# A change to a kernel

A Trainium2 kernel in raw Bass for eight cores. Each change is traced through the code before it is run; then its result is given, and at the end why.

## The inputs

From the reference program:

~~~python
kernel_name = 'mk_flamingo_gated_d4_seqx_r8_6dfb48'
~~~

The reference program's inputs, by name, type and shape, before any split over the cores:

~~~text
x: float32 [4, 512, 128]
ctx_1024: float32 [4, 77, 128]
mask_Bx1xSxS2_if1: int32 [4, 1, 512, 77]
mask_BxS2_bk0: bool [4, 77]
g_xattn: float32 [4]
g_ffn: float32 [4]
L0_xattn_qkv_w: float32 [384, 128]
L0_xattn_qkv_b: float32 [384]
L0_xattn_sa_out_w: float32 [128, 128]
L0_xattn_sa_out_b: float32 [128]
L0_xattn_in_proj_w: float32 [384, 128]
L0_xattn_in_proj_b: float32 [384]
L0_xattn_mha_out_w: float32 [128, 128]
L0_xattn_mha_out_b: float32 [128]
L0_xattn_lin1_w: float32 [512, 128]
L0_xattn_lin1_b: float32 [512]
L0_xattn_lin2_w: float32 [128, 512]
L0_xattn_lin2_b: float32 [128]
L0_xattn_ln1_g: float32 [128]
L0_xattn_ln1_b: float32 [128]
L0_xattn_ln2_g: float32 [128]
L0_xattn_ln2_b: float32 [128]
L0_xattn_ln3_g: float32 [128]
L0_xattn_ln3_b: float32 [128]
L0_ffn_gate_w: float32 [16, 128]
L0_ffn_gate_b: float32 [16]
L0_ffn_We1: float32 [16, 128, 64]
L0_ffn_be1: float32 [16, 64]
L0_ffn_We2: float32 [16, 64, 128]
L0_ffn_be2: float32 [16, 128]
L0_ffn_We3: float32 [16, 128, 64]
L0_ffn_be3: float32 [16, 64]
L0_ffn_ws1: float32 [128, 128]
L0_ffn_bs1: float32 [128]
L0_ffn_ws2: float32 [128, 128]
L0_ffn_bs2: float32 [128]
L0_ffn_ws3: float32 [128, 128]
L0_ffn_bs3: float32 [128]
L1_xattn_Wv: float32 [8, 8]
L1_xattn_Wk: float32 [8, 8]
L1_xattn_Wq: float32 [8, 8]
L1_xattn_Wo: float32 [128, 128]
L1_xattn_bo: float32 [128]
L1_ffn_gate_w: float32 [8, 128]
L1_ffn_gate_b: float32 [8]
L1_ffn_W1: float32 [8, 128, 512]
L1_ffn_b1: float32 [8, 512]
L1_ffn_W2: float32 [8, 512, 128]
L1_ffn_b2: float32 [8, 128]
L2_xattn_ln_x_w: float32 [128]
L2_xattn_ln_x_b: float32 [128]
L2_xattn_ln_l_w: float32 [128]
L2_xattn_ln_l_b: float32 [128]
L2_xattn_Wq: float32 [128, 512]
L2_xattn_Wkv: float32 [128, 1024]
L2_xattn_q_scale: float32 [64]
L2_xattn_k_scale: float32 [64]
L2_xattn_Wo: float32 [512, 128]
L2_xattn_ln_o_w: float32 [128]
L2_xattn_ln_o_b: float32 [128]
L2_ffn_gate_w: float32 [8, 128]
L2_ffn_expert_bias: float32 [8]
L2_ffn_w1: float32 [8, 128, 352]
L2_ffn_w2: float32 [8, 352, 128]
L2_ffn_w3: float32 [8, 128, 352]
L3_xattn_Wq1: float32 [128, 128]
L3_xattn_Wk1: float32 [128, 128]
L3_xattn_Wv1: float32 [128, 128]
L3_xattn_Wq2: float32 [128, 128]
L3_xattn_Wk2: float32 [128, 128]
L3_xattn_Wv2: float32 [128, 128]
L3_xattn_fc1_w: float32 [128, 128]
L3_xattn_fc1_b: float32 [128]
L3_xattn_fc2_w: float32 [128, 128]
L3_xattn_fc2_b: float32 [128]
L3_xattn_ln1_g: float32 [128]
L3_xattn_ln1_b: float32 [128]
L3_xattn_ln2_g: float32 [128]
L3_xattn_ln2_b: float32 [128]
L3_xattn_ln3_g: float32 [128]
L3_xattn_ln3_b: float32 [128]
L3_ffn_W_fc: float32 [512, 128]
L3_ffn_b_fc: float32 [512]
L3_ffn_A_fc: float32 [16, 128]
L3_ffn_B_fc: float32 [512, 16]
L3_ffn_W_proj: float32 [128, 512]
L3_ffn_b_proj: float32 [128]
L3_ffn_A_proj: float32 [16, 512]
L3_ffn_B_proj: float32 [128, 16]
~~~

## The kernel

This version passes the check below. Parts that the changes do not touch are left out, as marked.

~~~python
from contextlib import ExitStack
import concourse.bass as bass
from concourse import mybir
F32 = mybir.dt.float32
I32 = mybir.dt.int32
U8 = mybir.dt.uint8
U16 = mybir.dt.uint16
BF16 = mybir.dt.bfloat16
ALU = mybir.AluOpType
ACT = mybir.ActivationFunctionType
AX = mybir.AxisListType
P = 128
B, T, S2 = 4, 512, 77
NT = T // P
HALF = T // 2
CORES = 8
J = 2
OWN, OTHER = 0, 1
# ... lines 19 to 39 left out
PAIR_NORMS = ["l0_in", "l0_1", "l0_2", "l0_3", "l0_moe", "l1_in", "l1_moe"]
OWN_NORMS = ["l2_lat", "l2_out", "l2_moe", "l3_in", "l3_1"]
HALF_NORMS = ["l3_2", "l3_3", "l3_ffn"]
def starts(widths):
    out, at = {}, 0
# ... lines 45 to 49 left out
class Order:
    def __init__(self, *pair, own=()):
        self.pair, self.own = list(pair), list(own)
    def __call__(self, name, j=J - 1):
        if name in self.pair:
            return self.pair.index(name) * J + j + 1
        return len(self.pair) * J + self.own.index(name) + 1
# ... lines 57 to 59 left out
    def tag(self, ins):
        ins.then_inc(self.s, 1)
        self.n += 1
# ... lines 63 to 65 left out
    def link(self, ins):
        self.tag(ins)
        self.settle()
def flamingo_kernel(nc, x, ctx_t, ctx_k, attn_mask, key_mask, earlier, half, gates, blocks, cols, rows, consts, picks, own_values,
                    gate16, be2, l1_gate, l2_gate, We1, We2, We3, W1, W2, w1, w2, w3, A_fc, B_fc, A_proj, B_proj, out):
    with ExitStack() as ctx:
# ... lines 72 to 80 left out
        psum = ctx.enter_context(nc.psum_tensor("psum", [P, 8, 512], F32))
        def bank(j, k):
            return psum[:, 4 * j + k, :]
# ... lines 84 to 87 left out
        picks_sb = sb("picks_sb", [P, P + 8 + 8 * P], U16)
# ... lines 89 to 103 left out
        own_values_sb = sb("own_values_sb", [P, 2, 5 * P], U16)
# ... lines 105 to 108 left out
        def blk(name):
            return blocks_sb[:, BLOCKS.index(name), :]
        def col(name):
            i = COLS.index(name)
            return cols_sb[:, i:i + 1]
# ... lines 114 to 124 left out
        FA = [sb(f"FA{j}", [P, T]) for j in range(J)]
        FB = [sb(f"FB{j}", [P, T]) for j in range(J)]
        FC = [sb(f"FC{j}", [P, T]) for j in range(J)]
# ... lines 128 to 136 left out
        def take(n, rows_=P):
            a = arena[0:rows_, used[0]:used[0] + n]
            used[0] += n
            assert used[0] <= 15104, used[0]
            return a
# ... lines 142 to 149 left out
        loaded_l0 = sem("loaded_l0")
# ... lines 151 to 159 left out
        ROUNDS = [(0, 1), (B - 1, B - 2)]
# ... lines 161 to 164 left out
        def setup_pe(pe):
# ... lines 166 to 168 left out
            nc.tensor.matmul(psum[:, 1, 0:P], blk("l1_k"), blk("l1_q"), start=True, stop=True).then_inc(fold_prod, 1)
# ... lines 170 to 175 left out
        def setup_dve(dve):
            dve.wait_ge(loaded, 16 * len(FIRST_LOADS))
            nc.vector.tensor_tensor(qk_scale[:, :], col("l2_qs"), col("l2_ks"), ALU.mult).then_inc(setup_most, 1)
# ... lines 179 to 181 left out
            nc.vector.tensor_copy(blk("l1_q"), psum[:, 1, 0:P]).then_inc(folded, 1)
# ... lines 183 to 185 left out
            nc.vector.tensor_tensor(gated_bias[:, 1:2], col("l1_bo"), tg_sb[:, 1:2], ALU.mult).then_inc(folded, 1)
# ... lines 187 to 195 left out
        def stages_of(r):
            LAST = r == len(ROUNDS) - 1
            def rsem(name):
                return sem(f"{name}_{r}")
            norm_in = rsem("norm_in")
            norm_var = rsem("norm_var")
            norm_rstd = rsem("norm_rstd")
            norm_xn = rsem("norm_xn")
            norm_out = rsem("norm_out")
            norm_T = rsem("norm_T")
# ... lines 206 to 246 left out
            def dve_norm_stats(dve, ch, name, j):
                n = norm_tiles(name)
                dve.wait_ge(norm_in, norm(name, j))
                for t in range(n):
                    ch.tag(nc.vector.bn_stats(stats[j][:, t, :], norm_bank(name, j, 3)[:, t * P:(t + 1) * P]))
                ch.settle()
                for t in range(n):
                    ch.tag(nc.vector.bn_aggr(mv[j][:, t, :], stats[j][:, t, :]))
                ch.settle()
                if name == "l2_lat":
                    ins = nc.vector.tensor_scalar(var[j][:, 0:n], mv[j][:, 0:n, 1], 1.0 + EPS, EPS * EPS,
                                                  ALU.mult, ALU.add)
                else:
                    ins = nc.vector.tensor_scalar(var[j][:, 0:n], mv[j][:, 0:n, 1], EPS, None, ALU.add)
                ins.then_inc(norm_var, 1)
            def dve_norm_scale(dve, name, j):
                dve.wait_ge(norm_rstd, norm(name, j))
                for t in range(norm_tiles(name)):
                    nc.vector.tensor_scalar(XN[j][:, t, :], norm_bank(name, j, 3)[:, t * P:(t + 1) * P],
                                            mv[j][:, t, 0:1], rstd[j][:, t:t + 1],
                                            ALU.subtract, ALU.mult).then_inc(norm_xn, 1)
# ... lines 268 to 272 left out
            def pool_norm(pool, name, lanes=None):
                n = norm_tiles(name)
                for j in lanes or lanes_of(name):
                    pool.wait_ge(norm_var, norm(name, j))
                    nc.gpsimd.tensor_tensor(rstd[j][:, 0:n], var[j][:, 0:n], minus_half[:, 0:n], ALU.pow)\
                        .then_inc(norm_rstd, 1)
            def act_norm(act, name, buf, g=None, b=None, lanes=None):
                for j in lanes or lanes_of(name):
                    act.wait_ge(norm_out, norm(name, j))
                    dst = buf[j][:, :] if name in PAIR_NORMS else buf[OWN][:, tokens(j)]
                    src = norm_bank(name, j, 2)
                    if g is None:
                        ins = nc.scalar.activation(dst, src, ACT.Identity)
                    else:
                        ins = nc.scalar.activation(dst, src, ACT.Identity, bias=col(b), scale=col(g))
                    ins.then_inc(norm_T, 1)
            def first_max(ch, src, oh, mx, first, n, t):
                wide = [P, t, n]
                ch.link(nc.vector.tensor_reduce(mx, src, AX.X, ALU.max))
                ch.link(nc.vector.tensor_tensor(oh, src, mx.unsqueeze(2).to_broadcast(wide), ALU.is_equal))
                ch.link(nc.vector.tensor_tensor(oh, oh, first.unsqueeze(1).to_broadcast(wide), ALU.mult))
                ch.link(nc.vector.tensor_reduce(mx, oh, AX.X, ALU.max))
                ch.link(nc.vector.tensor_tensor(oh, oh, mx.unsqueeze(2).to_broadcast(wide), ALU.is_equal))
# ... lines 296 to 303 stand in the diff
            ctx_flat_made = rsem("ctx_flat_made")
            att_padded = rsem("att_padded")
            HU = 8
            FLAT = HU * S2
            CHUNKS = -(-FLAT // P)
            GROUP = 32
            UNITS_OF = {"l0": 2, "l1": 4}
            HEAD_DIM = {"l0": 16, "l1": 8}
            att_units = {"l0": [(j, t, 0) for j in range(J) for t in range(NT)],
                         "l1": [(j, 2 * tp + s, h) for j in range(J) for tp in range(NT // 2) for h in range(2)
                                for s in range(2)]}
# ... lines 315 to 326 stand in the diff
            k_heads = [take(2 * HU * S2) for _ in range(J)]
            ctx_flat = [take(CHUNKS * P) for _ in range(J)]
            v_flat = [take(CHUNKS * P).rearrange("p (c f) -> p c f", f=P) for _ in range(J)]
            mask_in = [FC[j][:, 0:NT * S2].bitcast(I32) for j in range(J)]
            blocked = [sb(f"blocked{j}", [P, NT * S2], BF16)[:, :] for j in range(J)]
            def flat_values(j):
                return psum[:, 4 * j:4 * j + 2, :].rearrange("p b n -> p (b n)")[:, 4 * P - P:4 * P + 4 * P]
            def pe_keys_values(j, keys, values):
                nc.tensor.matmul(bank(j, 0)[:, 0:S2], keys, ctxT[j][:, :], start=True, stop=True)
                for c in range(CHUNKS):
                    last = nc.tensor.matmul(flat_values(j)[:, c * P:(c + 1) * P], ctx_flat[j][:, c * P:(c + 1) * P],
                                            values, start=True, stop=True)
                return last
            def dve_own_values(j, layer):
                own = own_values_sb[:, ("l0", "l1").index(layer), :].bitcast(BF16)
                return nc.vector.tensor_tensor(v_flat[j].rearrange("p c f -> p (c f)"), flat_values(j), own, ALU.mult)
            def group_parts(layer, group):
# ... lines 344 to 351 stand in the diff
                return psum[:, 4:6, :].rearrange("p b n -> p (b n)")[:, 0:CHUNKS * P]
            def by_head(w):
# ... lines 354 to 379 stand in the diff
                        last = nc.tensor.transpose(turned_chunks()[:, c * P:(c + 1) * P],
                                                   weights[u % RING][:, c * P:(c + 1) * P], ident)
                    last.then_inc(att_turned, 1)
                def outputs_of(b):
                    j, t, _ = units[ub * b]
                    pe.wait_ge(att_moved, base + ub * (b + 1))
                    parts_of = [group_parts(layer, g) for g in range(P // GROUP)]
                    for i in range(max(len(chunks) for _, chunks in parts_of)):
                        for g, (half, chunks) in enumerate(parts_of):
                            if i < len(chunks):
                                rows_ = slice(g * GROUP, (g + 1) * GROUP)
                                w = weights_t[(b * ub // 2 + half) % 4]
                                last = nc.tensor.matmul(psum[rows_, 6 + j, t * P:(t + 2) * P],
                                                        v_flat[j][:, chunks[i], rows_], w[:, chunks[i], :],
# ... lines 394 to 416 stand in the diff
                if second_norm:
                    second_norm()
                for n in range(1, RING - 1):
                    exps(n)
                for n in range(len(units)):
                    u, g, s = base + n, n // 2, n % 2
                    if n + RING - 1 < len(units):
                        exps(n + RING - 1)
                    act.wait_ge(att_turned, u + 1)
                    if g >= 4:
                        act.wait_ge(att_pv, base + 2 * (g - 4) + 2)
                    nc.scalar.activation(weights_t[g % 4][:, :, s * P:(s + 1) * P],
                                         turned_chunks().rearrange("p (c q) -> p c q", q=P), ACT.Copy).then_inc(att_moved, 1)
                    if n in meanwhile:
# ... lines 431 to 482 stand in the diff
                for j in range(J):
                    pe_norm_in(pe, "l0_in", j, XT[j][:, :], 0 if r == 0 else None)
                if r == 0:
                    setup_pe(pe)
                    pe_keep_warm(bank(1, 2), 4)
                    setup_spread_pe(pe)
                    pe.wait_ge(setup_most, 3)
                for j in range(J):
                    pe_norm_out(pe, "l0_in", j)
                pe.wait_ge(folded, 1)
                for j in range(J):
                    pe.wait_ge(norm_T, norm("l0_in", j))
                    nc.tensor.matmul(bank(j, 3), blk("l0_v"), FA[j][:, :], start=True, stop=True).then_inc(l0_prod, 1)
                for j in range(J):
                    pe.wait_ge(l0_dve, l0_d("r1", j))
                    pe_norm_in(pe, "l0_1", j, FC[j][:, :], warm=2)
                pe.wait_ge(ctx_flat_made, J)
                pe.wait_ge(loaded_l0, 16 * len(L0_LOADS))
                for j in range(J):
                    pe_keys_values(j, blk("l0_k"), blk("l0_mv")).then_inc(l0_prod, 1)
                for j in range(J):
                    pe_norm_out(pe, "l0_1", j)
                for j in range(J):
                    pe.wait_ge(norm_T, norm("l0_1", j))
                    nc.tensor.matmul(bank(j, 3), blk("l0_q"), FA[j][:, :], start=True, stop=True).then_inc(l0_prod, 1)
                pe.wait_ge(l0_act, l0_a("q", 0))
# ... lines 509 to 515 stand in the diff
                    pe_norm_in(pe, "l0_2", j, FB[j][:, :])
                for j in range(J):
                    pe_norm_out(pe, "l0_2", j)
                for j in range(J):
                    pe.wait_ge(norm_T, norm("l0_2", j))
                    for c in range(4):
                        last = nc.tensor.matmul(bank(j, c), blk(f"l0_up{c}"), FA[j][:, :], start=True, stop=True)
                    last.then_inc(l0_prod, 1)
                for j in range(J):
                    pe.wait_ge(l0_act, l0_a("up", j))
# ... lines 526 to 529 left out
                for j in range(J):
                    pe.wait_ge(l0_dve, l0_d("r3", j))
                    pe_norm_in(pe, "l0_3", j, FB[j][:, :])
                for j in range(J):
                    pe_norm_out(pe, "l0_3", j)
            def l0_attn_act(act):
                act_norm(act, "l0_in", FA)
                for j in range(J):
                    act.wait_ge(l0_prod, l0_p("kv", j))
                    nc.scalar.activation(k_feat[j], bank(j, 0)[:, 0:S2], ACT.Identity, bias=col("l0_bk"))\
                        .then_inc(l0_act, 1)
                act_norm(act, "l0_1", FA, "ln1_g", "ln1_b")
                for j in range(J):
# ... lines 543 to 551 stand in the diff
                    for c in range(4):
                        last = nc.scalar.activation(hidden[j][:, c * T:(c + 1) * T], bank(j, c), ACT.Relu,
                                                    bias=col(f"l0_bup{c}"))
                    last.then_inc(l0_act, 1)
                act_norm(act, "l0_3", FA, "ln3_g", "ln3_b")
            def l0_attn_dve(dve, ch):
                for j in range(J):
                    dve_norm_stats(dve, ch, "l0_in", j)
                if r == 0:
# ... lines 561 to 569 left out
                for j in range(J):
                    dve.wait_ge(l0_prod, l0_p("sa", j))
                    nc.vector.scalar_tensor_tensor(FC[j][:, :], bank(j, 3), col("l0_bo"), FA[j][:, :],
                                                   ALU.add, ALU.add).then_inc(l0_dve, 1)
                dve_norm(dve, ch, "l0_1")
                def keys_values(j):
                    dve.wait_ge(l0_act, l0_a("k", j))
                    ch.tag(dve_own_values(j, "l0"))
                    nc.vector.tensor_tensor(k_heads[j][:, 0:HU * S2].rearrange("p (h s) -> p h s", s=S2),
                                            k_feat[j].unsqueeze(1).to_broadcast([P, HU, S2]),
# ... lines 580 to 588 stand in the diff
                for j in range(J):
                    dve.wait_ge(l0_prod, l0_p("down", j))
                    nc.vector.scalar_tensor_tensor(FB[j][:, :], bank(j, 0), col("l0_bdown"), FA[j][:, :],
                                                   ALU.add, ALU.add).then_inc(l0_dve, 1)
                dve_norm(dve, ch, "l0_3")
                for j in range(J):
                    dve.wait_ge(norm_T, norm("l0_3", j))
                    nc.vector.scalar_tensor_tensor(XT[j][:, :], FA[j][:, :], tg_sb[:, 0:1], XT[j][:, :],
                                                   ALU.mult, ALU.add).then_inc(x_new, 1)
            def l0_attn_pool(pool):
                pool_norm(pool, "l0_in")
                pool.wait_ge(ctx_in, 16 * 2 * J * (r + 1))
                for j in range(J):
                    nc.gpsimd.memset(ctx_flat[j][:, FLAT:], 0.0)
                    nc.gpsimd.tensor_copy(by_head(ctx_flat[j][:, 0:FLAT]),
                                          ctxT[j][:, :].unsqueeze(1).to_broadcast([P, HU, S2])).then_inc(ctx_flat_made, 1)
# ... lines 605 to 608 left out
            route_e = rsem("route_e")
            route_x = rsem("route_x")
# ... lines 611 to 630 left out
            def route_centre(ch, name, logits, n, js=PAIR):
# ... lines 632 to 636 left out
                for j, s in zip(js, src):
                    nc.vector.tensor_tensor(logit[j][:, :, 0:n], s, route_max[j].unsqueeze(2).to_broadcast(wide),
                                            ALU.subtract).then_inc(route_e, 1)
# ... lines 640 to 693 left out
            PAIRS = 8
            l0m_prod = rsem("l0m_prod")
            l0m_p = Order("gate", "turn", "y")
            l0m_route = rsem("l0m_route")
            l0m_ct = rsem("l0m_ct")
            l0m_early = rsem("l0m_early")
            l0m_pair = rsem("l0m_pair")
            l0m_mid = rsem("l0m_mid")
            l0m_front = rsem("l0m_front")
            l0m_silu = rsem("l0m_silu")
            l0m_hid = rsem("l0m_hid")
            l0m_back = rsem("l0m_back")
            l0m_units = [(p, j) for p in range(PAIRS) for j in range(J)]
            l0m_ahead = l0m_units[:L0_EARLY] + [(PAIRS, j) for j in range(J)]
            def l0_moe_pe(pe):
# ... lines 709 to 714 left out
                for j in range(J):
                    pe.wait_ge(norm_T, norm("l0_moe", j))
                    pe_logits(pe, bank(j, 2), FA[j], gate16_sb[:, :], 16).then_inc(l0m_prod, 1)
# ... lines 718 to 724 left out
                for v, (p, j) in enumerate(l0m_ahead):
                    if v == L0_EARLY:
                        for i in range(J):
                            pe.wait_ge(l0m_route, i + 1)
                            pe_turn_combine(pe, bank(i, 2), i, 16).then_inc(l0m_prod, 1)
# ... lines 730 to 732 left out
                for j in range(J):
                    pe.wait_ge(l0m_mid, len(l0m_ahead) - J + j + 1)
                    nc.tensor.matmul(bank(j, 3), blk("l0_s2"), m0_hid[j], start=True, stop=False).then_inc(l0m_back, 1)
# ... lines 736 to 756 left out
                pe_keys_values(0, blk("l1_q"), blk("l1_v")).then_inc(l1_prod, 1)
                back(len(l0m_units) - 1)
            def l0_moe_act(act):
                act_norm(act, "l0_moe", FA)
                route_exp(act, "l0", 16)
                for v, (p, j) in enumerate(l0m_ahead):
                    if v == L0_EARLY:
                        for i in range(J):
                            act.wait_ge(l0m_prod, l0m_p("turn", i))
                            nc.scalar.activation(combine_f[i], turned(bank(i, 2), 16), ACT.Copy)
                            nc.scalar.activation(combine_t[i], turned(bank(i, 2), 16), ACT.Copy).then_inc(l0m_ct, 1)
# ... lines 768 to 771 left out
                    nc.scalar.activation(m0_lin[j], bank(j, 1), ACT.Identity,
                                         bias=col(f"be3_{p}" if p < PAIRS else "bs3")).then_inc(l0m_pair, 1)
                for u, (p, j) in enumerate(l0m_units):
                    if u >= L0_EARLY:
                        act.wait_ge(l0m_front, u + 1)
                        act.wait_ge(l0m_hid, u - J + 1)
                        nc.scalar.activation(m0_gate[j], bank(j, 0), ACT.Silu, bias=col(f"be1_{p}")).then_inc(l0m_silu, 1)
            def l0_moe_dve(dve, ch):
# ... lines 780 to 802 left out
                for u, (p, j) in enumerate(l0m_units):
# ... lines 804 to 815 left out
                    nc.vector.tensor_tensor(m0_hid[j], bank(j, 2), mid, ALU.mult).then_inc(l0m_hid, 1)
                for j in range(J):
                    dve.wait_ge(l0m_back, len(l0m_units) + j + 1)
                    nc.vector.scalar_tensor_tensor(XT[j][:, :], bank(j, 3), tg_sb[:, 4:5], XT[j][:, :],
                                                   ALU.mult, ALU.add).then_inc(x_new, 1)
            def l0_moe_pool(pool):
                pool_norm(pool, "l0_moe")
                for v, (p, j) in enumerate(l0m_ahead):
                    pool.wait_ge(l0m_pair, v + 1)
                    dst = m0_early[v] if p < PAIRS else m0_hid[j]
                    nc.gpsimd.tensor_tensor(dst, m0_gate[j], m0_lin[j], ALU.mult).then_inc(l0m_mid, 1)
# ... lines 827 to 833 stand in the diff
                return eng.tensor_tensor(k_heads[j].rearrange("p (h s) -> p h s", s=S2),
                                         k_feat[j].unsqueeze(1).to_broadcast([P, 16, S2]),
                                         const("heads8").unsqueeze(2).to_broadcast([P, 16, S2]), ALU.mult)
# ... lines 837 to 847 stand in the diff
                                               ALU.mult, ALU.add).then_inc(x_new, 1)
            def l1_attn_pe(pe):
                for j in range(J):
                    pe.wait_ge(x_new, x_blk("l0_moe", j))
                    pe_norm_in(pe, "l1_in", j, XT[j][:, :], warm=12)
                    if j == 0:
                        pe_keys_values(1, blk("l1_q"), blk("l1_v")).then_inc(l1_prod, 1)
                def normed(j):
# ... lines 856 to 858 left out
                    pe.wait_ge(norm_T, norm("l1_in", j))
                    pe.wait_ge(l1_dve, j + 1)
                def second_batch():
                    normed(1)
                    pe.wait_ge(l1_keys, 1)
                normed(0)
                if not LAST:
                    att_pe(pe, "l1", FA, second_batch)
                    for j in range(J):
                        l1_out_pe(pe, j)
                    return
# ... lines 870 to 890 stand in the diff
                def values(j):
                    dve_norm_scale(dve, "l1_in", j)
                    dve.wait_ge(l1_act, l1_a("k", j))
                    return dve_own_values(j, "l1")
                ch.tag(values(0))
                l1_head_keys(nc.vector, 0).then_inc(l1_dve, 1)
                def second_batch():
                    values(1).then_inc(l1_dve, 1)
# ... lines 899 to 906 stand in the diff
            def l1_attn_pool(pool):
# ... lines 908 to 914 stand in the diff
            l1m_p = Order("gate", own=("count", "turn"))
            l1m_route = rsem("l1m_route")
            logits_kept[r] = l1m_route
            l1m_r = Order("logits", own=("chosen", "combine"))
            l1m_ct = sem("l1m_ct")
            l1m_front = sem("l1m_front")
            l1m_act = sem("l1m_act")
            l1m_back = sem("l1m_back")
# ... lines 923 to 930 left out
            before = sb("before", [P, 2, NT + 1, E8])
# ... lines 932 to 944 left out
            def l1_gate_pe(pe):
# ... lines 946 to 951 left out
                for j in PAIR:
                    pe.wait_ge(norm_T, norm("l1_moe", j))
                    pe_logits(pe, route_bank(j), FA[j], l1_gate_sb[:, :], E8).then_inc(l1m_prod, 1)
# ... lines 955 to 958 left out
            def l1_moe_pe(pe):
                pe.wait_ge(loaded_later, 16 * len(LATER_LOADS))
                pe.wait_ge(norm_T, norm("l1_moe", OWN))
                pe_logits(pe, psum[:, 6, :], FA[OWN], l1_gate_sb[:, :], E8).then_inc(l1m_prod, 1)
# ... lines 963 to 997 left out
                pe.wait_ge(x_new, x_blk("l1_attn", OTHER))
# ... lines 999 to 1002 left out
                pe.wait_ge(norm_T, norm("l1_moe", OTHER))
                pe_logits(pe, route_bank(OTHER), FA[OTHER], l1_gate_sb[:, :], E8).then_inc(l1m_prod, 1)
# ... lines 1005 to 1025 left out
            def l1_moe_act(act):
                for e in range(E8):
# ... lines 1028 to 1030 left out
                    for c in range(4):
                        last = nc.scalar.activation(m1_hid[e % 2][:, c * T:(c + 1) * T], psum[:, c, :], ACT.Relu,
                                                    bias=col(f"l1_b1_{e}_{c}"))
# ... lines 1034 to 1038 left out
                    if e == 2:
                        act.wait_ge(route_e, route("l1"))
# ... lines 1041 to 1045 left out
                    if 1 <= e <= EARLY:
                        act.wait_ge(l1m_back, e)
                        nc.scalar.activation(m1_out[e - 1], psum[:, 6 + (e - 1) % 2, :], ACT.Identity,
                                             bias=col(f"l1_b2_{e - 1}")).then_inc(l1m_early, 1)
                    if e == 1:
                        act_norm(act, "l1_moe", FA, lanes=(OTHER,))
            def l1_keep_logits(dve, j, dst_bank):
                dve.wait_ge(l1m_prod, l1m_p("gate", j))
                at = ROUNDS[r][j] * NT
# ... lines 1055 to 1061 left out
            def l1_moe_dve(dve, ch):
# ... lines 1063 to 1073 left out
                nc.vector.tensor_tensor(l, l, m.unsqueeze(2).to_broadcast(wide), ALU.subtract).then_inc(route_e, 1)
                dve.wait_ge(route_x, route("l1"))
# ... lines 1076 to 1082 left out
                dve.sem_inc(l1m_route, 1)
# ... lines 1084 to 1107 left out
                for e in range(E8):
# ... lines 1109 to 1114 left out
                    dst = FB[j][:, :] if e == 0 else m1_part[e % 2]
# ... lines 1116 to 1141 left out
            EXPS = 6
# ... lines 1143 to 1200 left out
            def l2_attn_pe(pe):
                j = OWN
                for h in range(2):
                    pe.wait_ge(x_new, x_blk("l1_moe", h))
# ... lines 1205 to 1255 left out
                def scores(m):
                    p, kc = m // KC, m % KC
                    if kc == 0 and p >= 1:
                        pe.wait_ge(l2_qt, p + 1)
                    for e in range(2):
                        if m >= 2:
                            pe.wait_ge(l2_e, 2 * (m - 2) + e + 1)
                        else:
                            pe.wait_ge(l2_qt, 2 * m + e + 1)
                        r = slice(HD * e, HD * e + HD)
                        nc.tensor.matmul(psum[0:key_rows(kc), 2 * (m % 2) + e, :], k_t[r, p, key_cols(kc)], q_t[r, p, :],
                                         start=True, stop=True).then_inc(l2_s, 1)
# ... lines 1268 to 1315 left out
            def l2_attn_act(act):
                j = OWN
                act.wait_ge(cn_out, 1)
                nc.scalar.activation(kv_ctx[:, :], psum[:, 5, 0:S2], ACT.Identity, bias=col("l2_xb"),
                                     scale=col("l2_xg")).then_inc(cn_T, 1)
# ... lines 1321 to 1349 left out
                for n in range(2 * STEPS):
# ... lines 1351 to 1353 left out
                    if n >= EXPS:
                        before = n - EXPS
                        act.wait_ge(l2_o, before + 1)
                        act.wait_ge(l2_added, added(before // (2 * KC), before // 2 % KC, before % 2))
# ... lines 1358 to 1360 left out
                    nc.scalar.activation(p_t[n % EXPS][0:k, :], psum[0:k, n % 4, :], ACT.Exp,
                                         bias=shift[:, :] if kc < 4 else shift_ctx[:, :],
                                         scale=k_inv[0:k, kc, h:h + 1]).then_inc(l2_e, 1)
                for h in range(2):
                    act.wait_ge(l2_y, h + 1)
                    nc.scalar.activation(FA[j][:, tokens(h)], projected(h), ACT.Copy).then_inc(l2_yT, 1)
# ... lines 1367 to 1376 left out
            def context_norm_end(dve):
                dve.wait_ge(cn_rstd, 1)
                nc.vector.tensor_scalar(ctx_tok[:, :], ctx_tok[:, :], ctx_mv[:, 0:1], ctx_rstd[:, :],
                                        ALU.subtract, ALU.mult).then_inc(cn_xn, 1)
            def l2_attn_dve(dve, ch):
                j = OWN
                dve_norm(dve, ch, "l2_lat")
                for t in range(NT):
                    dve.wait_ge(l2_qsq, t + 1)
                    nc.vector.tensor_reduce(q_len[:, t, :], q_sq[t % 2].rearrange("p (h d) -> p h d", d=HD),
                                            AX.X, ALU.add).then_inc(l2_qred, 1)
# ... lines 1388 to 1405 left out
                nc.vector.reciprocal(k_inv[0:S2, 4, :], k_inv[0:S2, 4, :]).then_inc(l2_kscale, 1)
# ... lines 1407 to 1519 left out
            def l2_moe_pe(pe):
# ... lines 1521 to 1527 left out
                pe_logits(pe, psum[:, 4, :], FA[j], l2_gate_sb[:, :], E8).then_inc(l2m_prod, 1)
# ... lines 1529 to 1538 left out
                def front(n):
# ... lines 1540 to 1545 left out
                    at = slice(c * P, c * P + m)
# ... lines 1547 to 1570 left out
            def l2_moe_act(act):
# ... lines 1572 to 1576 left out
                nc.scalar.activation(combine_t[j][0:3 * E8, :], turned(psum[:, 5, :], E8), ACT.Copy).then_inc(l2m_ct, 1)
# ... lines 1578 to 1583 left out
            def l2_moe_dve(dve, ch):
# ... lines 1585 to 1594 left out
                def scale_input(e):
# ... lines 1596 to 1598 left out
                    nc.vector.tensor_tensor(m2_x[e % 2], psum[:, 4 + e % 2, :], FA[j][:, :], ALU.mult).then_inc(l2m_x, 1)
# ... lines 1600 to 1667 left out
            def l3_attn_pe(pe):
# ... lines 1669 to 1690 left out
                def scores(t):
                    if t >= 2:
                        pe.wait_ge(s3_exp, t - 1)
                    k = (t + 1) * P
                    dst, identity = psum[:, t % 2, :], picks_sb[:, 0:P].bitcast(BF16)
                    nc.tensor.matmul(dst[:, 0:k], identity, hidden_keys[:, 0:k], start=True, stop=False)
                    nc.tensor.matmul(dst[:, t * P:k], identity, later_keys, start=False, stop=False)
                    nc.tensor.matmul(dst[:, 0:k], fb[:, t * P:k], fc[:, 0:k], start=False, stop=True).then_inc(s3_score, 1)
# ... lines 1699 to 1739 left out
                nc.tensor.matmul(mine_bank[1][:, 0:1], blk("l3_q2"), token0, start=True, stop=True).then_inc(l3_prod, 1)
# ... lines 1741 to 1755 left out
                nc.tensor.matmul(mine_bank[0], blk("l3_f1"), fa[:, MINE], start=True, stop=True).then_inc(l3_prod, 1)
# ... lines 1757 to 1803 left out
            def l3_attn_dve(dve, ch):
# ... lines 1805 to 1819 left out
                def centre(t):
                    dve.wait_ge(s3_score, t + 1)
                    if t >= 3:
                        dve.wait_ge(s3_exp, t - 2)
                    ch.link(nc.vector.tensor_reduce(s3_m[t % 3], psum[:, t % 2, 0:(t + 1) * P], AX.X, ALU.max))
                    nc.vector.tensor_scalar(s3_m[t % 3], s3_m[t % 3], -INV_SQRT8, None, ALU.mult).then_inc(s3_max, 1)
# ... lines 1826 to 1944 left out
        L0_LOADS = [block_loads("l0_q", "l1_q"), (own_values_sb[:, :, :], own_values), block_loads("l1_v", "l2_q0")]
# ... lines 1946 to 1963 left out
        SP, PE, ACTIVATION, DVE, POOL = range(5)
# ... lines 1965 to 2064 left out
def kernel(**inputs):
# ... lines 2066 to 2089 left out
    for core in range(CORES):
        own = core * B // CORES
# ... lines 2092 to 2106 left out
~~~

## The check

Each version is built for the chip and then run in the instruction-level simulator with its race detector on. The run must end, and the outputs must be finite and agree with the reference within bounds. A version can fail by a data race, a semaphore race, a deadlock, NaN or inf, wrong values, a read of memory that it has not written, or a refusal by the build. The simulator fills memory that was never written with NaN and refuses most reads of bytes that still belong to an earlier tile.

## Change 1, to the kernel above

~~~diff
--- before.py
+++ after.py
@@ -296,8 +296,6 @@
             att_scores = rsem("att_scores")
             att_centred = rsem("att_centred")
             att_exps = rsem("att_exps")
-            att_inv = rsem("att_inv")
-            att_normed = rsem("att_normed")
             att_turned = rsem("att_turned")
             att_moved = rsem("att_moved")
             att_pv = rsem("att_pv")
@@ -315,12 +313,13 @@
             att_base = {"l0": 0, "l1": len(att_units["l0"])}
             used[0] = 0
             RING = 4
+            SUM_LAG = 5
             weights = [take(CHUNKS * P) for _ in range(RING)]
             weights_t = [take(CHUNKS * 2 * P).rearrange("p (c q) -> p c q", q=2 * P) for _ in range(4)]
             k_feat = [take(S2) for _ in range(J)]
             row_max = [take(HU) for _ in range(RING)]
-            row_sum = [take(HU) for _ in range(RING)]
-            row_inv = [take(HU) for _ in range(RING)]
+            recips = [take(T) for _ in range(J)]
+            own_ones = take(CHUNKS * P).rearrange("p (c f) -> p c f", f=P)
             ATT_END = used[0]
             KEPT = 15104 - J * (2 * HU * S2 + 2 * CHUNKS * P)
             used[0] = max(ATT_END, KEPT)
@@ -344,8 +343,19 @@
                 wide = GROUP // HEAD_DIM[layer] * S2
                 half, g = (0, group) if layer == "l0" else divmod(group, 2)
                 return half, range(g * wide // P, ((g + 1) * wide - 1) // P + 1)
-            def score_banks(u):
-                return psum[:, 2 * (u % 2):2 * (u % 2) + 2, 0:4 * S2].rearrange("p b (h s) -> p b h s", s=S2)
+            def score_banks(slot):
+                return psum[:, 2 * (slot % 2):2 * (slot % 2) + 2, 0:4 * S2].rearrange("p b (h s) -> p b h s", s=S2)
+            def sums_of(layer, slot):
+                n, units = slot - SUM_LAG, att_units[layer]
+                if n < 0 or (layer == "l1" and units[n][2] == 0):
+                    return []
+                return [n] if layer == "l0" else [n - 2, n]
+            def att_slot_count(layer, n):
+                size = len(att_units[layer])
+                before = 0 if layer == "l0" else att_slot_count("l0", len(att_units["l0"]) + SUM_LAG - 1)
+                return before + min(n + 1, size) + sum(1 for k in range(size, n + 1) if sums_of(layer, k))
+            def spread_sums(slot):
+                return psum[:, 2 * (slot % 2), 4 * S2:4 * S2 + P]
             def by_bank(w):
                 return w.rearrange("p (b h s) -> p b h s", b=2, s=S2)
             def turned_chunks():
@@ -354,26 +364,48 @@
                 return w.rearrange("p (h s) -> p h s", s=S2)
             def att_pe(pe, layer, Q, second_batch, meanwhile={}):
                 units, base, ub = att_units[layer], att_base[layer], UNITS_OF[layer]
+                def slot(n):
+                    if n >= 2:
+                        pe.wait_ge(att_centred, att_slot_count(layer, n - 2))
+                    for m in sums_of(layer, n):
+                        last = sums(n, m)
+                    if n < len(units):
+                        last = scores(n)
+                    elif not sums_of(layer, n):
+                        return
+                    last.then_inc(att_scores, 1)
+                def sums(n, m):
+                    half = units[m][2]
+                    pe.wait_ge(att_moved, base + m + 1)
+                    parts_of = [(g, group_parts(layer, g)) for g in range(P // GROUP)]
+                    parts_of = [(g, chunks) for g, (of, chunks) in parts_of if layer == "l0" or of == half]
+                    w, at = weights_t[(base + m) // 2 % 4], slice(m % 2 * P, (m % 2 + 1) * P)
+                    for i in range(max(len(chunks) for _, chunks in parts_of)):
+                        for g, chunks in parts_of:
+                            if i < len(chunks):
+                                rows_ = slice(g * GROUP, (g + 1) * GROUP)
+                                last = nc.tensor.matmul(spread_sums(n)[rows_, :], own_ones[:, chunks[i], rows_],
+                                                        w[:, chunks[i], at], start=(i == 0), stop=(i == len(chunks) - 1))
+                    return last
                 def scores(n):
                     j, t, half = units[n]
-                    u = base + n
                     if layer == "l0" and n == len(units) // J:
                         pe.wait_ge(l0_act, l0_a("q", 1))
-                    if n >= 2:
-                        pe.wait_ge(att_centred, u - 1)
-                    for q in range(2):
-                        h = half * HU + 4 * q
-                        dst = psum[:, 2 * (u % 2) + q, 0:4 * S2]
-                        if layer == "l1":
-                            nc.tensor.matmul(dst, picks_sb[:, 0:P].bitcast(BF16),
+                    dst = [psum[:, 2 * (n % 2) + q, 0:4 * S2] for q in range(2)]
+                    if layer == "l1":
+                        for q in range(2):
+                            nc.tensor.matmul(dst[q], picks_sb[:, 0:P].bitcast(BF16),
                                              blocked[j][:, t * S2:(t + 1) * S2].unsqueeze(1).to_broadcast([P, 4, S2]),
                                              start=True, stop=False)
-                        last = nc.tensor.matmul(dst, Q[j][:, t * P:(t + 1) * P], k_heads[j][:, h * S2:(h + 4) * S2],
+                    for q in range(2):
+                        h, dim = half * HU + 4 * q, HEAD_DIM[layer]
+                        own = slice(h * dim, (h + 4) * dim)
+                        last = nc.tensor.matmul(dst[q], Q[j][own, t * P:(t + 1) * P], k_heads[j][own, h * S2:(h + 4) * S2],
                                                 start=(layer == "l0"), stop=True)
-                    last.then_inc(att_scores, 1)
+                    return last
                 def turn(n):
                     u = base + n
-                    pe.wait_ge(att_normed, u + 1)
+                    pe.wait_ge(att_exps, u + 1)
                     if n >= 1:
                         pe.wait_ge(att_moved, u)
                     for c in range(CHUNKS):
@@ -394,23 +426,24 @@
                                                         start=(i == 0), stop=(i == len(chunks) - 1))
                     last.then_inc(att_pv, ub)
                 for n in range(RING):
-                    scores(n)
+                    slot(n)
                 second_batch()
                 pe.wait_ge(att_padded, 1 if layer == "l0" else 2)
                 for n in range(len(units)):
-                    if n + RING < len(units):
-                        scores(n + RING)
+                    slot(n + RING)
                     turn(n)
                     if n >= ub and n % ub == 0:
                         outputs_of(n // ub - 1)
                     if n in meanwhile:
                         meanwhile[n]()
+                slot(len(units) + RING)
                 outputs_of(len(units) // ub - 1)
+                pe.wait_ge(att_centred, att_slot_count(layer, len(units) + SUM_LAG - 1))
             def att_act(act, layer, scale, second_norm=None, meanwhile={}):
                 units, base = att_units[layer], att_base[layer]
                 def exps(n):
                     u = base + n
-                    act.wait_ge(att_centred, u + 1)
+                    act.wait_ge(att_centred, att_slot_count(layer, n))
                     w = weights[u % RING][:, 0:FLAT]
                     nc.scalar.activation(w, w, ACT.Exp, scale=scale).then_inc(att_exps, 1)
                 exps(0)
@@ -431,52 +464,52 @@
                         meanwhile[n]()
             def att_dve(dve, ch, layer, second_batch, meanwhile={}):
                 units, base = att_units[layer], att_base[layer]
-                def centre(n):
-                    j, t, half = units[n]
-                    u = base + n
-                    w, m = weights[u % RING][:, 0:FLAT], row_max[u % RING]
-                    s = score_banks(u)
-                    dve.wait_ge(att_scores, u + 1)
-                    if n >= RING:
-                        dve.wait_ge(att_turned, u - RING + 1)
-                    ch.link(nc.vector.tensor_reduce(m.rearrange("p (b h) -> p b h", b=2), s, AX.X, ALU.max))
-                    nc.vector.tensor_tensor(by_bank(w), s, m.rearrange("p (b h) -> p b h", b=2).unsqueeze(3)
-                                            .to_broadcast([P, 2, 4, S2]), ALU.subtract).then_inc(att_centred, 1)
-                centre(0)
-                centre(1)
+                def slot(n):
+                    live = n < len(units)
+                    if not live and not sums_of(layer, n):
+                        return
+                    dve.wait_ge(att_scores, att_slot_count(layer, n))
+                    for m in sums_of(layer, n)[-1:]:
+                        j, t, _ = units[m]
+                        last = nc.vector.reciprocal(recips[j][:, t * P:(t + 1) * P], spread_sums(n))
+                        if live:
+                            ch.tag(last)
+                    if live:
+                        u = base + n
+                        w, m = weights[u % RING][:, 0:FLAT], row_max[u % RING]
+                        s = score_banks(n)
+                        if n >= RING:
+                            dve.wait_ge(att_turned, u - RING + 1)
+                        ch.link(nc.vector.tensor_reduce(m.rearrange("p (b h) -> p b h", b=2), s, AX.X, ALU.max))
+                        last = nc.vector.tensor_tensor(by_bank(w), s, m.rearrange("p (b h) -> p b h", b=2).unsqueeze(3)
+                                                       .to_broadcast([P, 2, 4, S2]), ALU.subtract)
+                    last.then_inc(att_centred, 1)
+                slot(0)
+                slot(1)
                 second_batch()
-                for n in range(len(units)):
-                    u = base + n
-                    if n + 2 < len(units):
-                        centre(n + 2)
-                    dve.wait_ge(att_exps, u + 1)
-                    ch.link(nc.vector.tensor_reduce(row_sum[u % RING], by_head(weights[u % RING][:, 0:FLAT]), AX.X, ALU.add))
-                    if n >= RING:
-                        dve.wait_ge(att_normed, u - RING + 1)
-                    nc.vector.reciprocal(row_inv[u % RING], row_sum[u % RING]).then_inc(att_inv, 1)
+                for n in range(2, len(units) + SUM_LAG):
+                    slot(n)
                     if n in meanwhile:
                         meanwhile[n]()
-            def att_pool(pool, layer, meanwhile={}):
+            def heads_dve(dve, layer, j):
+                dve.wait_ge(att_pv, att_base[layer] + len(att_units[layer]) // J * (j + 1))
+                dve.wait_ge(att_centred, att_slot_count(layer, len(att_units[layer]) // J * (j + 1) + SUM_LAG - 1))
+                return nc.vector.tensor_tensor(FC[j][:, :], psum[:, 6 + j, :], recips[j], ALU.mult)
+            def att_pool(pool, layer):
+                own = own_values_sb[:, ("l0", "l1").index(layer), :].bitcast(BF16)
+                pool.wait_ge(loaded_l0, 16 * len(L0_LOADS))
+                nc.gpsimd.tensor_copy(own_ones.rearrange("p c f -> p (c f)"), own)
                 for u in range(RING):
                     last = nc.gpsimd.memset(weights[u][:, FLAT:], 0.0)
                 last.then_inc(att_padded, 1)
-                for u in range(att_base[layer], att_base[layer] + len(att_units[layer])):
-                    pool.wait_ge(att_inv, u + 1)
-                    w = by_head(weights[u % RING][:, 0:FLAT])
-                    nc.gpsimd.tensor_tensor(w, w, row_inv[u % RING].unsqueeze(2).to_broadcast([P, HU, S2]), ALU.mult)\
-                        .then_inc(att_normed, 1)
-                    if u - att_base[layer] in meanwhile:
-                        meanwhile[u - att_base[layer]]()
-            def att_halves(layer):
-                return att_base[layer] + len(att_units[layer])
             x_new = rsem("x_new")
             x_blk = Order("l0_attn", "l0_moe", "l1_attn", "l1_moe", "l2_attn", "l2_moe", own=("l3_attn", "l3_ffn"))
             l0_prod = rsem("l0_prod")
             l0_p = Order("sa", "kv", "q", "mo", "up", "down")
             l0_act = rsem("l0_act")
-            l0_a = Order("k", "q", "ca", "up")
+            l0_a = Order("k", "q", "up")
             l0_dve = rsem("l0_dve")
-            l0_d = Order("r1", "kv", "r2", "r3")
+            l0_d = Order("r1", "kv", "ca", "r2", "r3")
             used[0] = 0
             hidden = [take(4 * T) for _ in range(J)]
             def l0_attn_pe(pe):
@@ -509,7 +542,9 @@
                 pe.wait_ge(l0_dve, l0_d("kv", 0))
                 att_pe(pe, "l0", FB, lambda: pe.wait_ge(l0_dve, l0_d("kv", 1)))
                 for j in range(J):
-                    pe.wait_ge(l0_act, l0_a("ca", j))
+                    pe.wait_ge(l0_dve, l0_d("ca", j))
+                    if r == 0 and j == 0:
+                        nc.tensor.matmul(bank(0, 3)[:, 0:1], blk("l0_mo"), col("l0_bmv"), start=True, stop=True)
                     nc.tensor.matmul(bank(j, 2), blk("l0_mo"), FC[j][:, :], start=True, stop=True).then_inc(l0_prod, 1)
                 for j in range(J):
                     pe.wait_ge(l0_dve, l0_d("r2", j))
@@ -543,9 +578,6 @@
                     act.wait_ge(l0_prod, l0_p("q", j))
                     nc.scalar.activation(FB[j][:, :], bank(j, 3), ACT.Identity, bias=col("l0_bq")).then_inc(l0_act, 1)
                 att_act(act, "l0", 0.25)
-                for j in range(J):
-                    act.wait_ge(att_pv, att_halves("l0"))
-                    nc.scalar.activation(FC[j][:, :], psum[:, 6 + j, :], ACT.Identity, bias=col("l0_bmv")).then_inc(l0_act, 1)
                 act_norm(act, "l0_2", FA, "ln2_g", "ln2_b")
                 for j in range(J):
                     act.wait_ge(l0_prod, l0_p("up", j))
@@ -580,9 +612,13 @@
                                             const("heads16").unsqueeze(2).to_broadcast([P, HU, S2]), ALU.mult)\
                         .then_inc(l0_dve, 1)
                 keys_values(0)
-                att_dve(dve, ch, "l0", lambda: keys_values(1))
+                att_dve(dve, ch, "l0", lambda: keys_values(1),
+                        {len(att_units["l0"]) // J + SUM_LAG: lambda: heads_dve(dve, "l0", 0).then_inc(l0_dve, 1)})
+                heads_dve(dve, "l0", 1).then_inc(l0_dve, 1)
                 for j in range(J):
                     dve.wait_ge(l0_prod, l0_p("mo", j))
+                    if r == 0 and j == 0:
+                        ch.link(nc.vector.tensor_tensor(col("l0_bmo"), bank(0, 3)[:, 0:1], col("l0_bmo"), ALU.add))
                     nc.vector.scalar_tensor_tensor(FB[j][:, :], bank(j, 2), col("l0_bmo"), FA[j][:, :],
                                                    ALU.add, ALU.add).then_inc(l0_dve, 1)
                 dve_norm(dve, ch, "l0_2")
@@ -827,7 +863,7 @@
             l1_prod = rsem("l1_prod")
             l1_p = Order("kv", "o")
             l1_act = rsem("l1_act")
-            l1_a = Order("k", "ca")
+            l1_a = Order("k")
             l1_dve = rsem("l1_dve")
             l1_keys = rsem("l1_keys")
             def l1_head_keys(eng, j):
@@ -837,11 +873,8 @@
             def l1_out_bank(j):
                 return psum[:, 4, :] if LAST and j == OTHER else bank(j, 2) if not LAST else psum[:, 6, :]
             def l1_out_pe(pe, j):
-                pe.wait_ge(l1_act, l1_a("ca", j))
+                pe.wait_ge(l1_dve, J + j + 1)
                 nc.tensor.matmul(l1_out_bank(j), blk("l1_o"), FC[j][:, :], start=True, stop=True).then_inc(l1_prod, 1)
-            def l1_heads_act(act, j):
-                act.wait_ge(att_pv, att_base["l1"] + len(att_units["l1"]) // J * (j + 1))
-                nc.scalar.activation(FC[j][:, :], psum[:, 6 + j, :], ACT.Copy).then_inc(l1_act, 1)
             def l1_add_dve(dve, j):
                 dve.wait_ge(l1_prod, l1_p("o", j))
                 nc.vector.scalar_tensor_tensor(XT[j][:, :], l1_out_bank(j), tg_sb[:, 1:2], XT[j][:, :],
@@ -870,21 +903,16 @@
                 def own_norm_in():
                     pe.wait_ge(x_new, x_blk("l1_attn", OWN))
                     pe_norm_in(pe, "l1_moe", OWN, XT[OWN][:, :])
-                att_pe(pe, "l1", FA, second_batch, {10: lambda: l1_out_pe(pe, OWN), 12: own_norm_in,
+                att_pe(pe, "l1", FA, second_batch, {11: lambda: l1_out_pe(pe, OWN), 13: own_norm_in,
                                                     15: lambda: pe_norm_out(pe, "l1_moe", OWN)})
             def l1_attn_act(act):
                 for j in range(J):
                     act.wait_ge(l1_prod, l1_p("kv", j))
                     nc.scalar.activation(k_feat[j], bank(j, 0)[:, 0:S2], ACT.Copy).then_inc(l1_act, 1)
                 act_norm(act, "l1_in", FA, lanes=(0,))
-                att_act(act, "l1", 1.0 / float(P) ** 0.5, lambda: act_norm(act, "l1_in", FA, lanes=(1,)),
-                        {9: lambda: l1_heads_act(act, OWN)} if LAST else {})
+                att_act(act, "l1", 1.0 / float(P) ** 0.5, lambda: act_norm(act, "l1_in", FA, lanes=(1,)),)
                 if LAST:
-                    l1_heads_act(act, OTHER)
                     act_norm(act, "l1_moe", FA, lanes=(OWN,))
-                else:
-                    for j in range(J):
-                        l1_heads_act(act, j)
             def l1_attn_dve(dve, ch):
                 for j in range(J):
                     dve_norm_stats(dve, ch, "l1_in", j)
@@ -899,8 +927,11 @@
                     for j in range(J):
                         ch.tag(nc.vector.tensor_scalar(XT[j][:, :], XT[j][:, :], gated_bias[:, 1:2], None, ALU.add))
                 att_dve(dve, ch, "l1", second_batch,
-                        {11: lambda: l1_add_dve(dve, OWN), 13: lambda: dve_norm_stats(dve, ch, "l1_moe", OWN),
-                         14: lambda: dve_norm_scale(dve, "l1_moe", OWN)} if LAST else {})
+                        {13: lambda: heads_dve(dve, "l1", 0).then_inc(l1_dve, 1)} | (
+                            {15: lambda: l1_add_dve(dve, OWN),
+                         17: lambda: dve_norm_stats(dve, ch, "l1_moe", OWN),
+                         19: lambda: dve_norm_scale(dve, "l1_moe", OWN)} if LAST else {}))
+                heads_dve(dve, "l1", 1).then_inc(l1_dve, 1)
                 if not LAST:
                     for j in range(J):
                         l1_add_dve(dve, j)
@@ -908,7 +939,9 @@
                 pool_norm(pool, "l1_in")
                 pool.wait_ge(l1_act, l1_a("k", 1))
                 l1_head_keys(nc.gpsimd, 1).then_inc(l1_keys, 1)
-                att_pool(pool, "l1", {13: lambda: pool_norm(pool, "l1_moe", (OWN,))} if LAST else {})
+                att_pool(pool, "l1")
+                if LAST:
+                    pool_norm(pool, "l1_moe", (OWN,))
             E8 = 8
             EARLY = 7
             l1m_prod = rsem("l1m_prod")
~~~

### Trace

1. Hunks in order.
 - Semaphores `att_inv` and `att_normed` are removed.
 - Arena: `row_sum` and `row_inv` go; `recips` (2 × 512) and `own_ones` (640) come, with `SUM_LAG = 5`.
 - New helpers `sums_of`, `att_slot_count`, `spread_sums`; `score_banks` takes a slot.
 - `att_pe`: slots replace scores, sums matmuls are added, score matmuls contract over 64 or 32 rows, `turn` waits on `att_exps`, and a final wait is added.
 - `att_act`: `exps` waits on a slot count.
 - `att_dve`: row sums are replaced by a reciprocal of PSUM; `heads_dve` writes FC. `att_pool` copies the mask and no longer normalises.
 - Orders: "ca" moves from `l0_a` to `l0_d` and leaves `l1_a`. `l0_bmv` is folded into `l0_bmo` through bank 3.
 - Layer l1: `l1_out_pe` waits on `l1_dve`; `meanwhile` indices move.

2. Space. CHUNKS = 5. `weights` 2560, `weights_t` 5120 (7680), `k_feat` 154 (7834), `row_max` 32 (7866), `recips` 1024 (8890), `own_ones` 640 (9530). KEPT = 15104 − 2·(1232 + 1280) = 10080, above 9530. The kept buffers do not move and end at 15104.

3. Slot counts. For l0, 8 units; slots 8 to 12 carry sums of units 3 to 7, total 13. For l1, 16 units; slot 16 has [9, 11], slots 17 and 18 have none (units 12 and 13 are half 0), slot 19 has [12, 14], slot 20 has [13, 15]: 19 more, ending at 32. PE issues slots 0–3, then n+4, then `slot(len(units) + RING)`: 0..12 and 0..20. DVE issues 0, 1, then `range(2, len(units) + SUM_LAG)`: the same set. Both skip 17 and 18 before incrementing. The counts agree.

4. Does the softmax denominator land on the right rows? The sum over keys of `own_ones[k, f] * w[k, q]` gives, for feature f, the sum of its head's exponentials. It takes the same chunks and rows as the value matmul. In l1 the units run (t0,h0), (t1,h0), (t0,h1), (t1,h1), so `[n - 2, n]` is one t with both halves, filling quadrants 0–1 and 2–3. `m % 2` and `(base + m) // 2 % 4` match ACT's `g % 4`, since base 8 gives 4 % 4 = 0. Each quadrant has its own start and stop.

5. The sums share a bank with scores: columns 308:436, inside 512. Does the scores' `start=True` spoil them? The Trainium skill on PSUM says it clears the bits and not the data; the sums group is already stopped. The numbers stay.

6. Narrow contraction. l0: rows 0:64 and 64:128; l1: 0:32, 32:64, 64:96, 96:128. Keys are multiplied by a head mask, so other rows add zero if heads are contiguous, as the value grouping has them. Could different row tiles collide? q = 0 and q = 1 go to different banks, and the next slot uses the other two. The l1 identity matmul covers all rows and so overlaps the narrow tile that follows. The Trainium skill on TensorE says matmuls complete in program order, so the increment on the last covers the earlier ones.

7. Bank reuse. PE slot n waits `att_slot_count(layer, n - 2)`, the previous user of banks 2(n%2) and +1. On DVE the reciprocal is tagged, and `ch.link` on the reduction settles it before the subtraction that increments `att_centred`. A slot without scores increments on the reciprocal itself. The reads are closed.

8. Early trips of l0. PE slot 4, turn 0 (exps 1), slot 5: centred 4, then `att_moved` 1, which follows turn 0. DVE slot 4 waits turned 1, already issued ahead of slot 5. ACT moves unit 0 after exps 3, needing centred 4; PE issued slot 3 in the prologue. Middle: PE at n = 5, slot 9 needs moved 5, available after turn 4. No cycle.

9. Who writes `own_ones` first? Pool copies it after `loaded_l0`, then four memsets, the last raising `att_padded`. Each Pool core keeps its own order, and completion needs all eight, so the copy is covered. The first sums are in slot 5, after PE's `att_padded` wait. Slots 0–4 have none. In l1 Pool's copy follows `norm_var` for both lanes, which follows the l0 MoE results, so the earlier sums and arena readers are over.

10. `weights_t` reuse: ACT writes unit 8's half after turned unit 8. The l1 sums of units 0 and 1 are in slots 7 and 8, at PE n = 3 and 4, before turn 8. Safe. `weights` are overwritten only after `att_turned`; with no Pool or DVE sum reading them, the removed waits guard nothing left.

11. `heads_dve` for l0. j = 0 at n = 9: pv 4 comes from `outputs_of(1)` at PE n = 4; centred 9 is slot 8, unit 3. j = 1: pv 8 and centred 13. Increments run r1, kv, ca, r2, r3, as in `l0_d`. PE's mo matmul for j = 1 writes bank 6 after both reads; its bank 2 write follows the last centred wait.

12. Bias fold. PE writes bank 3 column 0 with `l0_mo` times `l0_bmv`; scores there are centred. The following matmul raises "mo", DVE waits for it, adds into `l0_bmo`, links, then uses it. It happens only at r = 0, and round 1 reuses the result. FC viewed as I32 with 308 words shows that the F tiles are 4-byte; the dtype of `cols_sb` is on a left-out line.

13. l1 last round, for a cycle. DVE 13: heads 0, pv 16 from PE n = 8; `l1_dve` becomes 3 after head keys 1 and values 2. PE 11 waits 3: DVE slot 13 needs turned 8 + 10, which is turn 9. DVE 15: slot 15 needs turn 11, issued before PE's call at 11; then "o" arrives. PE 13 waits x_new from DVE 15; its slot 17 needs centred of slot 15. DVE 17 waits norm_in from PE 13. DVE 19: slot 19 is at PE n = 15, issued before `pe_norm_out`, needing centred of slot 16 and moved unit 14. Then norm_xn frees PE, and slot 20 and pv 24 follow. Pool reaches `pool_norm` freely. No cycle.

14. In the same round `heads_dve` for OTHER reads bank 7 and `recips[1]` after the loop, where ACT formerly read before OWN's `norm_T`. Could PE overwrite bank 7 sooner? Its first printed write is logits to bank 6; the OTHER projection waits `l1_dve` 4. Lines 963–997 and the m1 buffer placement are left out, so no overwrite is shown. In the earlier round both projections wait 3 and 4 directly.

15. No printed line yields a fault. The riskiest new access is DVE's bank 7 read late in the last round, closed by `pe.wait_ge(l1_dve, J + j + 1)` ahead of OTHER's projection as far as printed. The forecast is a pass, with residual doubt over those hidden lines.

Verdict before the run: it passes the check (chance of passing: 77 in 100).

### Result

The version passed the check. It also gave the right result on a Trainium2 chip.

## Why change 1 passed

A near version failed with a data race:

~~~text
PsumBankConflict: PSUM bank conflict (core 0): PE WRITE(psum) and the earlier DVE READ(psum) both use PSUM bank 2, partitions 0-31, and nothing orders them: the earlier instruction is DVE instruction #92 and engine PE is only synchronized with DVE instructions through #91.
Prior Instruction I-4212 : DVE Reciprocal wait:S[att_scores_0]>=12 out=[dt.float32@arena_set+8634:[[15104, 128], [1, 128]]] in=[dt.float32@psum_set+1332:[[4096, 128], [1, 128]]]  update:S[att_centred_0]++1
[cut]
~~~

From that version to this one (the hunks that bear on the fault; 5 others are left out):

~~~diff
--- before.py
+++ after.py
@@ -436,9 +439,10 @@
                 slot(len(units) + RING)
                 outputs_of(len(units) // ub - 1)
+                pe.wait_ge(att_centred, att_slot_count(layer, len(units) + SUM_LAG - 1))
             def att_act(act, layer, scale, second_norm=None, meanwhile={}):
                 units, base = att_units[layer], att_base[layer]
                 def exps(n):
                     u = base + n
-                    act.wait_ge(att_centred, att_slot[layer] + n + 1)
+                    act.wait_ge(att_centred, att_slot_count(layer, n))
                     w = weights[u % RING][:, 0:FLAT]
                     nc.scalar.activation(w, w, ACT.Exp, scale=scale).then_inc(att_exps, 1)
~~~

The tightest place is the hand-over from `att_pe` for l0 to the matmul into `bank(0, 2)`, which is PSUM bank 2. The sums of odd slots also sit in bank 2, read by the DVE `reciprocal` of `spread_sums(n)`.

The near version's message names that reader. `psum_set+1332` is 2·512 + 308, and `att_scores_0>=12` is l0 slot 11. Arena element 8634 is `recips[1]` at 8378 plus 256, so the reader handles unit 6.

The PE writer is cut off. It is likely `nc.tensor.matmul(bank(j, 2), blk("l0_mo"), ...)` for j = 0. Its wait, `l0_d("ca", 0)`, is met by `heads_dve` after DVE slot 9. On `att_centred`, PE's slot 12 waits only for the count of slot 10, which its reciprocal raises. Neither covers slot 11's reciprocal, DVE #92, and PE was synchronized only through #91.

The added line `pe.wait_ge(att_centred, att_slot_count(layer, len(units) + SUM_LAG - 1))` waits for 8 + 5 = 13 counts in l0, which includes slot 11.

The rule is in the message: a PE write and a DVE read of one bank and partitions need an order. The Trainium skill on PSUM says that if two such accesses meet in time in one bank and quadrant, the chip raises an error. The near version there: not run.

The trace in hindsight. Step 11 decided it: "its bank 2 write follows the last centred wait". The recount agrees: 13 for l0, 32 at the end of l1, arena 9530 below 10080. Step 15 ranked the late read of bank 7 as riskiest, while the near version broke at bank 2, a place step 11 closed in half a sentence without quoting the wait.

Step 7 rested partly on left-out lines of `settle`, step 12 on the dtype of `cols_sb`, and step 14 on the hidden lines of `l1_moe_pe` and the buffer placement there. The pass settles these for this build; the chip run gave the right result too, row tiles of step 6 included.

To carry over. When reads of a shared PSUM bank are made to lag behind the main loop, check that the first matmul after the loop into each such bank waits for the last lagging read, not merely for the consumer of an earlier batch.
